# Starting credit of one on the buffer-release and completion semaphores of the attention and output stages

A Trainium2 kernel in raw Bass, reviewed for correctness before it was run.

## The reference

~~~python
import numpy as np
import jax
import jax.numpy as jnp
def _softmax(x, axis=-1):
    return jax.nn.softmax(x, axis=axis)
def _gelu(x):
    return jax.nn.gelu(x, approximate=True)
def _silu(x):
    return jax.nn.silu(x)
def _sigmoid(x):
    return jax.nn.sigmoid(x)
def _layernorm(x, axis=-1, eps=1e-05):
    m = jnp.mean(x, axis=axis, keepdims=True)
    v = jnp.var(x, axis=axis, keepdims=True)
    return (x - m) / jnp.sqrt(v + eps)
def _scatter_add(tgt, idx, src, axis=0):
    return tgt.at[idx].add(src)
def _segment_sum(src, seg, n):
    return jax.ops.segment_sum(src, seg, n)
kernel_name = 'mk_vit_tower_d1_tok_img768_r4_1faef9'
def setup_inputs(seed: int=0):
    np.random.seed(seed)
    _w = jnp.asarray
    def _rec_inputs():
        import jax
        import jax.numpy as jnp
        _rk = jax.random.key(seed)
        x = -0.000147625 + 0.999875 * jax.random.normal(jax.random.fold_in(_rk, 1), (64, 12, 224, 224), jnp.float32)
        return x
    x = _rec_inputs()
    def _L0_tok_setup():
        import jax, jax.numpy as jnp
        import numpy as np
        IMG = 224
        PATCH = 16
        EMBED = 192
        C = 12
        B = 64
        key = jax.random.key(seed)
        k1, k2 = jax.random.split(key)
        x = jax.random.normal(k1, (B, C, IMG, IMG), dtype=jnp.float32)
        channel_weights = jax.random.normal(k2, (C, EMBED), dtype=jnp.float32)
        return {'x': x, 'channel_weights': channel_weights}
    _L0_tok_all = _L0_tok_setup()
    _L0_tok_in = {k: v for k, v in _L0_tok_all.items() if k in ('channel_weights',)}
    del _L0_tok_all
    def _L0_attn_setup():
        import jax, jax.numpy as jnp
        import numpy as np
        key = jax.random.key(seed)
        ks = jax.random.split(key, 4)
        B, S, D = (8, 512, 192)
        lim = (6.0 / (D + D)) ** 0.5
        Z = jax.random.normal(ks[0], (B, S, D), dtype=jnp.float32)
        Wq = jax.random.uniform(ks[1], (D, D), dtype=jnp.float32, minval=-lim, maxval=lim)
        Wk = jax.random.uniform(ks[2], (D, D), dtype=jnp.float32, minval=-lim, maxval=lim)
        Wv = jax.random.uniform(ks[3], (D, D), dtype=jnp.float32, minval=-lim, maxval=lim)
        bq = jnp.zeros((D,), dtype=jnp.float32)
        bk = jnp.zeros((D,), dtype=jnp.float32)
        bv = jnp.zeros((D,), dtype=jnp.float32)
        return {'Z': Z, 'Wq': Wq, 'bq': bq, 'Wk': Wk, 'bk': bk, 'Wv': Wv, 'bv': bv}
    _L0_attn_all = _L0_attn_setup()
    _L0_attn_in = {k: v for k, v in _L0_attn_all.items() if k in ('Wq', 'bq', 'Wk', 'bk', 'Wv', 'bv')}
    del _L0_attn_all
    def _L0_ffn_setup():
        import jax, jax.numpy as jnp
        import numpy as np
        DIM = 192
        NUM_EXPERTS = 4
        NUM_HEADS = 12
        HEAD_DIM = DIM // NUM_HEADS
        MLP_HID = 4 * DIM
        FC1_OUT = MLP_HID + 3 * DIM
        FC2_IN = MLP_HID + DIM
        FC2_OUT = 2 * DIM
        CAP_FACTOR = 0.5
        LN_EPS = 1e-06
        key = jax.random.key(seed)
        ks = jax.random.split(key, 4)
        B, N = (8, 256)
        return {'x': jax.random.normal(ks[0], (B, N, DIM), jnp.float32), 'w_router': jax.random.normal(ks[1], (NUM_EXPERTS, DIM), jnp.float32) * 0.02, 'gamma1': jnp.ones((DIM,), jnp.float32), 'beta1': jnp.zeros((DIM,), jnp.float32), 'w1': jax.random.normal(ks[2], (FC1_OUT, DIM), jnp.float32) * 0.02, 'b1': jnp.zeros((FC1_OUT,), jnp.float32), 'w2': jax.random.normal(ks[3], (FC2_OUT, FC2_IN), jnp.float32) * 0.02, 'b2': jnp.zeros((FC2_OUT,), jnp.float32)}
    _L0_ffn_all = _L0_ffn_setup()
    _L0_ffn_in = {k: v for k, v in _L0_ffn_all.items() if k in ('w_router', 'gamma1', 'beta1', 'w1', 'b1', 'w2', 'b2')}
    del _L0_ffn_all
    return {'x': x, 'L0_tok_channel_weights': _L0_tok_in['channel_weights'], 'L0_attn_Wq': _L0_attn_in['Wq'], 'L0_attn_bq': _L0_attn_in['bq'], 'L0_attn_Wk': _L0_attn_in['Wk'], 'L0_attn_bk': _L0_attn_in['bk'], 'L0_attn_Wv': _L0_attn_in['Wv'], 'L0_attn_bv': _L0_attn_in['bv'], 'L0_ffn_w_router': _L0_ffn_in['w_router'], 'L0_ffn_gamma1': _L0_ffn_in['gamma1'], 'L0_ffn_beta1': _L0_ffn_in['beta1'], 'L0_ffn_w1': _L0_ffn_in['w1'], 'L0_ffn_b1': _L0_ffn_in['b1'], 'L0_ffn_w2': _L0_ffn_in['w2'], 'L0_ffn_b2': _L0_ffn_in['b2']}
def reference(x, L0_tok_channel_weights, L0_attn_Wq, L0_attn_bq, L0_attn_Wk, L0_attn_bk, L0_attn_Wv, L0_attn_bv, L0_ffn_w_router, L0_ffn_gamma1, L0_ffn_beta1, L0_ffn_w1, L0_ffn_b1, L0_ffn_w2, L0_ffn_b2):
    import jax
    import jax.numpy as jnp
    def _L0_tok_ref(x, channel_weights):
        import jax, jax.numpy as jnp
        import numpy as np
        IMG = 224
        PATCH = 16
        EMBED = 192
        C = 12
        B = 64
        Bb, Cc, H, W = x.shape
        K = PATCH
        n = H // K
        pooled = x.reshape(Bb, Cc, n, K, n, K).sum(axis=(3, 5))
        out = jnp.einsum('bcij,ce->bije', pooled, channel_weights)
        return out.reshape(Bb, n * n, EMBED)
    def _L0_attn_ref(Z, Wq, bq, Wk, bk, Wv, bv):
        import jax, jax.numpy as jnp
        import numpy as np
        D = Z.shape[-1]
        scale = 1.0 / D ** 0.5
        Q = jnp.einsum('bsd,ed->bse', Z, Wq) + bq
        K = jnp.einsum('bsd,ed->bse', Z, Wk) + bk
        V = jnp.einsum('bsd,ed->bse', Z, Wv) + bv
        scores = jnp.einsum('bqd,bkd->bqk', Q, K) * scale
        attn = jax.nn.softmax(scores, axis=-1)
        Z_hat = jnp.einsum('bqk,bkd->bqd', attn, V)
        return Z_hat
    def _L0_ffn_ref(x, w_router, gamma1, beta1, w1, b1, w2, b2):
        import jax, jax.numpy as jnp
        import numpy as np
        DIM = 192
        NUM_EXPERTS = 4
        NUM_HEADS = 12
        HEAD_DIM = DIM // NUM_HEADS
        MLP_HID = 4 * DIM
        FC1_OUT = MLP_HID + 3 * DIM
        FC2_IN = MLP_HID + DIM
        FC2_OUT = 2 * DIM
        CAP_FACTOR = 0.5
        LN_EPS = 1e-06
        B, N, C = x.shape
        E = NUM_EXPERTS
        cap = int(CAP_FACTOR * N)
        m = np.array([C // 2 ** (E - 1 - e) for e in range(E)])
        in_mask = (np.arange(C)[None, :] < m[:, None]).astype(np.float32)
        in_mask = jnp.asarray(in_mask)
        out_mask = jnp.concatenate([in_mask, in_mask], axis=-1)
        logits = jnp.einsum('bnc,ec->bne', x, w_router)
        probs = jax.nn.softmax(logits, axis=-1)
        gate, idx = jax.lax.top_k(jnp.swapaxes(probs, 1, 2), cap)
        dispatch = jax.nn.one_hot(idx, N, dtype=x.dtype)
        combine = dispatch * gate[..., None]
        mu = jnp.mean(x, -1, keepdims=True)
        var = jnp.var(x, -1, keepdims=True)
        y = (x - mu) * jax.lax.rsqrt(var + LN_EPS) * gamma1 + beta1
        xg = jnp.einsum('becn,bnd->becd', dispatch, y)
        xg = xg * in_mask[None, :, None, :]
        h = jnp.einsum('becd,fd->becf', xg, w1) + b1
        h = jnp.einsum('becn,becf->bnf', dispatch, h)
        x_mlp, x_qkv = (h[..., :MLP_HID], h[..., MLP_HID:])
        qkv = x_qkv.reshape(B, N, 3, NUM_HEADS, HEAD_DIM).transpose(2, 0, 3, 1, 4)
        q, k, v = (qkv[0], qkv[1], qkv[2])
        scale = HEAD_DIM ** (-0.5)
        attn = jax.nn.softmax(jnp.einsum('bhqd,bhkd->bhqk', q, k) * scale, axis=-1)
        x_attn = jnp.einsum('bhqk,bhkd->bhqd', attn, v)
        x_attn = x_attn.transpose(0, 2, 1, 3).reshape(B, N, C)
        x_mlp = jax.nn.gelu(x_mlp, approximate=False)
        y2 = jnp.concatenate([x_mlp, x_attn], axis=-1)
        yg = jnp.einsum('becn,bnf->becf', dispatch, y2)
        o = jnp.einsum('becf,of->beco', yg, w2) + b2
        o = o * out_mask[None, :, None, :]
        z = jnp.einsum('becn,beco->bno', combine, o)
        x_mlp2, x_attn2 = (z[..., :C], z[..., C:])
        return x + x_mlp2 + x_attn2
    h = _L0_tok_ref(x, L0_tok_channel_weights)
    h = h + _L0_attn_ref(_layernorm(h, axis=-1), L0_attn_Wq, L0_attn_bq, L0_attn_Wk, L0_attn_bk, L0_attn_Wv, L0_attn_bv)
    h = h + _L0_ffn_ref(_layernorm(h, axis=-1), L0_ffn_w_router, L0_ffn_gamma1, L0_ffn_beta1, L0_ffn_w1, L0_ffn_b1, L0_ffn_w2, L0_ffn_b2)
    return h
_drawn_inputs = setup_inputs
def setup_inputs(seed=0):
    import zlib
    import numpy as np
    out = dict(_drawn_inputs(seed))
    spreads = {'L0_attn_bq': (0.0, 0.8),
     'L0_attn_bk': (0.0, 2.0),
     'L0_attn_bv': (0.0, 2.0),
     'L0_ffn_gamma1': (1.0, 0.6),
     'L0_ffn_beta1': (0.0, 0.8),
     'L0_ffn_b1': (0.0, 0.8),
     'L0_ffn_b2': (0.0, 2.0)}
    factors = {'L0_attn_Wq': 8.0,
     'L0_attn_Wk': 8.0,
     'L0_attn_Wv': 8.0,
     'L0_ffn_w_router': 8.0,
     'L0_ffn_w1': 8.0,
     'L0_ffn_w2': 8.0}
    for name, (base, spread) in spreads.items():
        noise = np.random.default_rng([zlib.crc32(name.encode()), seed]).standard_normal(out[name].shape)
        drawn = base * np.exp(spread * noise) if base else spread * noise
        out[name] = jnp.asarray(drawn.astype(out[name].dtype))
    for name, factor in factors.items():
        out[name] = (out[name] * factor).astype(out[name].dtype)
    return out
~~~

## The kernel before

This version passed the check below.

Parts that the change does not touch are left out, as marked.

~~~python
from contextlib import ExitStack
import numpy as np
import concourse.bass as bass
from concourse import mybir
ALU = mybir.AluOpType
ACT = mybir.ActivationFunctionType
AX = mybir.AxisListType
F32 = mybir.dt.float32
F16 = mybir.dt.float16
C, SIDE, PATCH = 12, 224, 16
GRID = SIDE // PATCH
T = GRID * GRID
HT = T // 2
D = 192
DC = D // 2
E = 4
CAP = T // 2
H, DH = 12, 16
HID = 4 * D
F1 = HID + 3 * D
NF = HID // 128
Z = 2 * C + 1
ZS = Z + 1
U = E * ZS
GRP = 8
QUAD = 4
PAIR = 2
TILES = 3
PLANES = PAIR * C // TILES
PP = PLANES * GRID
XROW = PATCH * SIDE
NX = 3
NSTACK = 4
KS = 96
MISC = 4
W_LOADS = 20
NP = 4
REPLACED = -1.0
CONST = {}
_at = 0
for _name, _w in (("ident", 128), ("plane", TILES * PAIR * C), ("den", 128), ("mask8", 128), ("one13", 128),
                  ("mask4", 4 * 32 + 4 * 5), ("col8", GRP), ("col4", QUAD), ("rep25", 128), ("rep13", 128),
                  ("rep12", 24), ("mask2", 24), ("emask", 2 * E), ("last", U), ("rowsel", GRID), ("half", 16)):
    CONST[_name] = (_at, _w)
    _at += _w
NCONST = _at
def constants():
    c = np.zeros((128, NCONST), np.float32)
    def put(name, a):
        a = np.asarray(a, np.float32)
        at, w = CONST[name]
        c[: a.shape[0], at:at + w] = a.reshape(a.shape[0], w)
    p, q = np.arange(128)[:, None], np.arange(128)[None, :]
    put("ident", p == q)
    plane = np.zeros((PP, TILES, PAIR * C))
    for t in range(TILES):
        for r in range(PP):
            plane[r, t, t * PLANES + r // GRID] = 1
    put("plane", plane)
    put("den", (p // 32 == q // 32) & (p % 32 == DH))
# ... lines 61 to 198 left out
LINKS = {"norm1": 3, "shift1": 2, "stream": 3, "gates": 11, "choose": 10, "chosen": 0, "spread": 6, "residual": 0}
CHOOSE = (5, 5, 3)
# ... lines 201 to 205 left out
def bass_vit_tower(nc, x, cw, Wq, bq, Wk, bk, Wv, bv, w_router, gamma, beta, w1, b1, w2, b2, consts, out):
    B = x.shape[0]
    NG = B // GRP
# ... lines 209 to 213 left out
    with ctx:
        def sb(name, shape, dt=F32):
            return ctx.enter_context(nc.sbuf_tensor(name, shape, dt))
        def sem(name):
            return ctx.enter_context(nc.semaphore(name))
# ... lines 219 to 252 left out
        UT = sb("UT", [U, GRP, T])
# ... lines 254 to 260 left out
        shiftT = sb("shiftT", [6, 2, T], F16)
        late = sb("late", [HT, max(NP * 2 * T, 2 * GRP * U)])
        Pb = late[:, 0:NP * 2 * T].rearrange("p (n q t) -> p n q t", n=NP, q=2)
        u_tok = late[:, 0:2 * GRP * U].rearrange("p (n e z) -> p n e z", n=2 * GRP, e=E)
        oT = sb("oT", [128, 3, T])
# ... lines 266 to 269 left out
        WR = sb("WR", [128, 148])
        G4 = sb("G4", [128, QUAD, D])
        WI = sb("WI", [2 * C, 48])
        M = sb("M", [U, F1])
        w2T = sb("w2T", [128, NF + 3, D])
        banks = [ctx.enter_context(nc.psum_tensor(f"bank{b}", [128, 512], F32)) for b in range(8)]
# ... lines 276 to 278 left out
        qk_dram = nc.dram_tensor("qk_scratch", (2, 2, 2, 2, DC, T), F16, kind="Internal").ap()
# ... lines 280 to 294 left out
        G = scratch(Z, D)
# ... lines 296 to 308 left out
        RT = sb("RT", [DC, 2, E])
# ... lines 310 to 312 left out
        L = P1[0:DC, :, :, :].rearrange("p a b c -> p (a b c)")[:, 0:2 * U].rearrange("p (c e z) -> p c e z", c=2, e=E)
# ... lines 314 to 328 left out
        peak_full = [sem(f"peak_full{s}") for s in range(2)]
        peak_free = [sem(f"peak_free{s}") for s in range(2)]
        score_full = [sem(f"score_full{s}") for s in range(2)]
        score_free = [sem(f"score_free{s}") for s in range(2)]
        probs_used = [sem(f"probs_used{s}") for s in range(NP)]
        x_in = [sem(f"x_in{s}") for s in range(NX)]
        pooled, masked = sem("pooled"), sem("masked")
# ... lines 336 to 351 left out
        hi_ready, lo_ready = sem("hi_ready"), sem("lo_ready")
        qk_out = sem("qk_out")
        stack_in = [sem(f"stack_in{s}") for s in range(NSTACK)]
        vals_ready = sem("vals_ready")
        peaks_ready = sem("peaks_ready")
        shift_ready = sem("shift_ready")
        shift_in = [sem(f"shift_in{s}") for s in range(2)]
        oT_ready = sem("oT_ready")
        rden_ready, onT_ready = sem("rden_ready"), sem("onT_ready")
        gated, fin_ready = sem("gated"), sem("fin_ready")
        out_done = [sem(f"out_done{s}") for s in range(2)]
        link = sem("link")
        waited = sem("waited")
# ... lines 365 to 392 left out
        def settled(eng):
            eng.sem_inc(waited, 1)
        turns = []
        for m in range(3):
            turns.append(([(wa_in[:, m, o, DC * c:DC * c + DC], DC * (2 * c + o), DC, DC)
                           for c in range(2) for o in range(2)], wa_T[:, m, :, :].rearrange("p c e -> p (c e)")))
        turns.append(([(wr_in[:, DC * c:DC * c + DC], E * c, E, DC) for c in range(2)],
                      RT[:, :, :].rearrange("p c e -> p (c e)")))
        turns.append(([(cwc[:, DC * c:DC * c + DC], C * c, C, DC) for c in range(2)],
                      cwcT[:, :, :].rearrange("p c e -> p (c e)")))
        for c in range(2):
            for f0 in range(0, 11, 4):
                fs = range(f0, min(f0 + 4, 11))
                end = min(128 * (fs[-1] + 1), F1)
                turns.append(([(w1_in[0:min(128, F1 - 128 * f), f, DC * c:DC * c + DC], 128 * (f - f0),
                                min(128, F1 - 128 * f), DC) for f in fs], w1T[:, c, 128 * f0:end]))
        for f0 in range(0, NF + 3, 2):
            fs = range(f0, min(f0 + 2, NF + 3))
            turns.append(([(w2_pad[:, o, 128 * f:128 * f + 128], D * (f - f0) + DC * o, DC, 128)
                           for f in fs for o in range(2)],
                          w2T[:, f0:fs[-1] + 1, :].rearrange("p f o -> p (f o)")))
        turns.append(([(Gc[:, DC * c:DC * c + DC], Z * c, Z, DC) for c in range(2)],
                      GcT[:, :, :].rearrange("p c e -> p (c e)")))
        NT = len(turns)
        @block.sync
        def _(sp):
            sp.dma_start(cst[:, :], consts).then_inc(cst_in, 16)
            for m, w in enumerate((Wq, Wk, Wv)):
                sp.dma_start(wa_in[:, m, :, :], w.rearrange("(o p) d -> p o d", p=DC)).then_inc(w_in, 16)
            sp.dma_start(cw_in[:, :], cw).then_inc(w_in, 16)
            sp.dma_start(G[0:C, :], cw).then_inc(w_in, 16)
            sp.dma_start(G[2 * C:Z, :], bv.rearrange("(a d) -> a d", a=1)).then_inc(w_in, 16)
            for m, b in enumerate((bq, bk)):
                for c in range(2):
                    sp.dma_start(QKp[:, m, c, 12:13], b[DC * c:DC * c + DC].rearrange("(p a) -> p a", a=1)) \
                        .then_inc(w_in, 16)
            sp.dma_start(wr_in[:, :], w_router).then_inc(w_in, 16)
            for m, b in enumerate((gamma, beta)):
                for c in range(2):
                    sp.dma_start(gb[:, m, c:c + 1], b[DC * c:DC * c + DC].rearrange("(p a) -> p a", a=1)) \
                        .then_inc(w_in, 16)
            sp.dma_start(w1_in[:, 0:10, :], w1[0:1280, :].rearrange("(f p) d -> p f d", p=128)).then_inc(w_in, 16)
            sp.dma_start(w1_in[0:F1 - 1280, 10, :], w1[1280:F1, :]).then_inc(w_in, 16)
            sp.dma_start(w2_in[:, :, :], w2.rearrange("(o p) f -> p o f", p=DC)).then_inc(w_in, 16)
            sp.dma_start(b1_in, b1.rearrange("(a f) -> a f", a=1)).then_inc(w_in, 16)
            sp.dma_start(b2_in[:, 0:2, :], b2.rearrange("(a o f) -> a o f", a=1, o=2)).then_inc(w_in, 16)
            sp.wait_ge(su_act, 2)
            sp.dma_start(G[C:2 * C, :], Vp).then_inc(su_dma, 16)
            sp.wait_ge(turn_free, NT - 1)
            sp.wait_ge(su_dve, 4)
            sp.dma_start(w2T[DH:DH + 1, NF, :], b2_in[:, 2, :]).then_inc(bias_in, 16)
            def project(at, G_, dg, i):
                n_ = G_ * GRP + i
                sp.wait_ge(hi_ready, 2 * n_ + 2)
                sp.wait_ge(lo_ready, 2 * n_ + 2)
                sp.dma_start(qk_dram[i % 2].rearrange("m s c p t -> p (m s c) t"),
                             qk16[:, :, :, :, :].rearrange("p m s c t -> p (m s c) t")).then_inc(qk_out, 16)
                sp.wait_ge(qk_out, 16 * n_ + 16)
                s = i % NSTACK
                for blk, (qp, kp) in enumerate(((0, 0), (0, 1), (1, 0))):
                    for m, st, part in ((0, qs, qp), (1, ks, kp)):
                        sp.dma_start(st[DH * blk:DH * blk + DH, s, :, :],
                                     qk_dram[i % 2, m, part].rearrange("c (h d) t -> d (c h) t", d=DH)) \
                            .then_inc(stack_in[s], 16)
            def shift(at, G_, dg, i, part):
                n_ = G_ * GRP + i
                sp.wait_ge(shift_ready, 2 * n_ + part + 1)
                sp.dma_start(qs[KS:KS + 1, i % NSTACK, 6 * part:6 * part + 6, :],
                             shiftT[:, part, :]).then_inc(shift_in[part], 16)
            def fc2(at, G_, dg, i, k):
                if k == 3:
                    n_ = G_ * GRP + i
                    sp.wait_ge(fin_ready, n_ + 1)
                    sp.dma_start(out[bass.ds(n_, 1)].rearrange("a (h p) d -> p (a h) d", p=HT),
                                 fin[:, i % 2, :, :]).then_inc(out_done[i % 2], 16)
            run(sp, {"project": project, "shift": shift, "fc2": fc2})
            for s in range(2):
                sp.wait_ge(out_done[s], 16 * B // 2)
        @block.tensor
        def _(pe):
            pe.wait_ge(cst_in, 16)
            pe.wait_ge(w_in, 16 * W_LOADS)
            for n_, (parts, dst) in enumerate(turns):
                if n_ == 4:
                    pe.wait_ge(su_dve, 1)
                if n_ == 11:
                    pe.wait_ge(su_dve, 2)
                if n_ == NT - 1:
                    pe.wait_ge(turn_free, 5)
                    for m in range(2):
                        for c in range(2):
                            for d in range(2):
                                mm = pe.matmul(banks[0][0:DC, 12 * (2 * m + c):12 * (2 * m + c) + 12],
                                               wa_T[:, m, d, DC * c:DC * c + DC], cwcT[:, d, :],
                                               start=(d == 0), stop=(d == 1))
                    mm.then_inc(su_pe, 1)
                    for d in range(2):
                        mm = pe.matmul(banks[1][0:C, 0:D], cwcT[:, d, :], wa_T[:, 2, d, :],
                                       start=(d == 0), stop=(d == 1))
                    mm.then_inc(su_pe, 1)
                    pe.wait_ge(su_dve, 5)
                if n_ >= MISC:
# ... lines 495 to 643 left out
                    ps, full = ring(at, "hid", (dg, i, b))
                    for j in range(2):
                        f = 2 * b + j
                        mm = pe.matmul(ps[:, T * j:T * j + T], M[:, 128 * f:128 * f + 128], UT[:, i, :],
                                       start=True, stop=True)
                    mm.then_inc(full, 1)
            def project(at, G_, dg, i):
                for n_, m in enumerate("qk"):
                    ps, full = ring(at, m, (dg, i))
                    for c in range(2):
                        f = HID + D * n_ + DC * c
                        mm = pe.matmul(ps[0:DC, T * c:T * c + T], M[:, f:f + DC], UT[:, i, :],
                                       start=True, stop=True)
                    mm.then_inc(full, 1)
            def values(at, G_, dg, i):
                ps, full = ring(at, "values", (dg, i))
                for h in range(2):
                    mm = pe.matmul(ps[0:HT, D * h:D * h + D], UT[:, i, HT * h:HT * h + HT],
                                   M[:, HID + 2 * D:F1], start=True, stop=True)
                mm.then_inc(full, 1)
            def peak(at, G_, dg, i, h):
                s = h % 2
                if h == 0:
                    pe.wait_ge(stack_in[i % NSTACK], 96 * (2 * G_ + i // NSTACK + 1))
                pe.wait_ge(peak_free[s], 6 * (GRP * G_ + i) + h // 2)
                for q in range(2):
                    mm = pe.matmul(peak_ps[s][0:HT, T * q:T * q + T],
                                   qs[0:KS, i % NSTACK, h, HT * q:HT * q + HT], ks[0:KS, i % NSTACK, h, :],
                                   start=True, stop=True)
                mm.then_inc(peak_full[s], 1)
            def shift(at, G_, dg, i, part):
                ps, full = ring(at, "shift", (dg, i, part))
                pe.wait_ge(peaks_ready, 2 * (GRP * G_ + i) + part + 1)
                for q in range(2):
                    mm = pe.transpose(ps[0:6, HT * q:HT * q + HT], peaks[:, part, q, :], ident[0:HT, 0:HT])
                mm.then_inc(full, 1)
            def score(at, G_, dg, i, h):
                s = h % 2
                if h % 6 == 0:
                    pe.wait_ge(shift_in[h // 6], 16 * (GRP * G_ + i + 1))
                pe.wait_ge(score_free[s], 6 * (GRP * G_ + i) + h // 2)
                for k in range(2):
                    mm = pe.matmul(score_ps[s][0:HT, T * k:T * k + T],
                                   ks[:, i % NSTACK, h, HT * k:HT * k + HT], qs[:, i % NSTACK, h, :],
                                   start=True, stop=True)
                mm.then_inc(score_full[s], 1)
            def mix(at, G_, dg, i, h):
                slot, k = at.uses(("O", (dg, i, h // 4)))
                if h % 4 == 0:
                    pe.wait_ge(misc_free[slot], k)
                if h == 0:
                    pe.wait_ge(vals_ready, GRP * G_ + i + 1)
                pe.wait_ge(score_free[h % 2], 6 * (GRP * G_ + i) + h // 2 + 1)
                j = 32 * (h % 4)
                for q in range(2):
                    mm = pe.matmul(misc_ps[slot][j:j + 32, 0:T], vals[:, i % 2, q, h, :], Pb[:, h % NP, q, :],
                                   start=(q == 0), stop=(q == 1))
                mm.then_inc(probs_used[h % NP], 1)
                if h % 4 == 3:
                    pe.wait_ge(probs_used[h % NP], 3 * (GRP * G_ + i) + h // NP + 1)
                    pe.sem_inc(misc_full[slot], 1)
            def norm(at, G_, dg, i, c):
                ps, full = ring(at, "den", (dg, i, c))
                pe.wait_ge(oT_ready, 3 * (GRP * G_ + i) + c + 1)
                pe.matmul(ps[:, 0:T], const("den"), oT[:, c, :], start=True, stop=True).then_inc(full, 1)
            def fc2(at, G_, dg, i, k):
                slot, n_ = at.uses(("B", (dg, i)))
                if k == 0:
                    pe.wait_ge(misc_free[slot], n_)
                h, parts = k // 2, (range(0, NF) if k % 2 == 0 else range(NF, NF + 3))
                if k == 1:
                    pe.wait_ge(onT_ready, 3 * (GRP * G_ + i) + 3)
                for f in parts:
                    lhs = hid[:, i, f, HT * h:HT * h + HT] if f < NF else onT[:, f - NF, HT * h:HT * h + HT]
                    mm = pe.matmul(misc_ps[slot][0:HT, D * h:D * h + D], lhs, w2T[:, f, :],
                                   start=(f == 0), stop=(f == NF + 2))
                if k == 3:
                    mm.then_inc(misc_full[slot], 1)
            run(pe, {"tokens": tokens, "norm1": norm1, "first_max": first_max, "shift1": shift1,
                     "first_exp": first_exp, "first_mix": first_mix, "stream": stream, "gates": gates,
                     "chosen": chosen, "turn_u": turn_u, "residual": residual, "hidden": hidden,
                     "project": project, "values": values, "peak": peak, "shift": shift, "score": score,
                     "mix": mix, "norm": norm, "fc2": fc2})
        @block.scalar
        def _(act):
            for n_, (parts, dst) in enumerate(turns):
                if n_ == NT - 1:
                    act.wait_ge(su_pe, 1)
                    act.copy(QKp[:, :, :, 0:12], banks[0][0:DC, 0:48].rearrange("p (m c k) -> p m c k", m=2, c=2)) \
                        .then_inc(su_act, 1)
                    act.wait_ge(su_pe, 2)
                    act.copy(Vp, banks[1][0:C, 0:D]).then_inc(su_act, 1)
                act.wait_ge(turn_full, n_ + 1)
                rows_ = parts[0][3]
                cols = parts[-1][1] + parts[-1][2]
                act.copy(dst, misc_ps[n_ % MISC][0:rows_, 0:cols]).then_inc(turn_free, 1)
# ... lines 740 to 757 left out
            def tokens(at, G_, dg, m):
# ... lines 759 to 764 left out
                act.wait_ge(planes_out, 4 * G_ + m + 1)
                act.sem_inc(free, 1)
            def evac(dst, src, free, ready, n_):
                act.copy(dst, src).then_inc(ready, 1)
                act.wait_ge(ready, n_)
                act.sem_inc(free, 1)
            def norm1(at, G_, dg):
                ps, free = ring(at, "aT", (dg,))
# ... lines 773 to 781 left out
            def first_exp(at, G_, dg, i):
                ps, free = ring(at, "first_exp", (dg, i))
                act.activation(P1[:, i % 2, :, :].rearrange("p a b -> p (a b)"), ps[0:HT, 0:2 * T], ACT.Exp,
                               scale=float(D) ** -0.5).then_inc(P1_ready, 1)
                act.wait_ge(P1_ready, GRP * G_ + i + 1)
                act.sem_inc(free, 1)
            def stream(at, G_, dg, q):
                ps, free = ring(at, "uT", (dg, q))
                evac(uT[:, :], ps[:, 0:T], free, uT_ready, 2 * G_ + q + 1)
                ps, free = ring(at, "zT", (dg, q))
                evac(zT[:, q, :], ps[:, 0:T], free, zT_ready, 2 * G_ + q + 1)
            def gates(at, G_, dg):
                act.wait_ge(gates_in, G_ + 1)
                act.activation(soft[:, 1, :], soft[:, 0, :], ACT.Exp).then_inc(gates_exp, 1)
            def turn_u(at, G_, dg, i):
                ps, free = ring(at, "turn_u", (dg, i))
                evac(UT[:, i, :], ps[0:U, 0:T], free, UT_ready, GRP * G_ + i + 1)
            def hidden(at, G_, dg, i):
                for b in range(NF // 2):
                    ps, free = ring(at, "hid", (dg, i, b))
                    act.activation(hid[:, i, 2 * b:2 * b + 2, :].rearrange("p a b -> p (a b)"),
                                   ps[:, 0:2 * T], ACT.Gelu).then_inc(free, 1)
            def project(at, G_, dg, i):
                n_ = GRP * G_ + i
                act.wait_ge(qk_out, 16 * n_)
                for m in range(2):
                    slot, k = at.uses(("qk"[m], (dg, i)))
                    act.wait_ge(misc_full[slot], k + 1)
                    act.copy(qk16[:, m, 0, :, :].rearrange("p c t -> p (c t)"), misc_ps[slot][0:DC, 0:2 * T]) \
                        .then_inc(hi_ready, 1)
            def shift(at, G_, dg, i, part):
                n_ = GRP * G_ + i
                ps, free = ring(at, "shift", (dg, i, part))
                act.wait_ge(shift_in[part], 16 * n_)
                evac(shiftT[:, part, :], ps[0:6, 0:T], free, shift_ready, 2 * n_ + part + 1)
            def score(at, G_, dg, i, h):
                s = h % 2
                n_ = GRP * G_ + i
                act.wait_ge(score_full[s], 6 * n_ + h // 2 + 1)
                act.wait_ge(probs_used[h % NP], 3 * n_ + h // NP)
                act.activation(Pb[:, h % NP, :, :].rearrange("p a b -> p (a b)"), score_ps[s][0:HT, 0:2 * T],
                               ACT.Exp, scale=float(DH) ** -0.5).then_inc(score_free[s], 1)
            def mix(at, G_, dg, i, h):
                if h % 4 == 3:
                    c = h // 4
                    n_ = GRP * G_ + i
                    ps, free = ring(at, "O", (dg, i, c))
                    act.wait_ge(onT_ready, 3 * n_ + c)
                    evac(oT[:, c, :], ps[:, 0:T], free, oT_ready, 3 * n_ + c + 1)
            run(act, {"load": load, "tokens": tokens, "norm1": norm1, "shift1": shift1,
                      "first_exp": first_exp, "stream": stream, "gates": gates, "turn_u": turn_u,
                      "hidden": hidden, "project": project, "shift": shift, "score": score, "mix": mix})
        @block.vector
        def _(dve):
            dve.memset(qs[:, :, :, :], 0.0)
            dve.memset(vals[:, :, :, :, :], 1.0)
            dve.memset(z_tok[:, :, :, :], 0.0)
            dve.memset(a_tok[:, :, :, :], 0.0).then_inc(zeroed_dve, 1)
            dve.wait_ge(zeroed_dve, 1)
            dve.memset(a_tok[:, :, :, 12:14], 1.0)
            dve.memset(zs[:, :, :], 1.0)
            dve.memset(A_rep[:, :, :], 0.0)
            dve.memset(S_rep[:, :], 0.0)
            for s in range(MISC):
                pass
            dve.memset(w2_pad, 0.0).then_inc(zeroed_dve, 1)
            dve.wait_ge(zeroed_dve, 2)
            dve.wait_ge(w_in, 16 * W_LOADS)
            dve.wait_ge(cst_in, 16)
            k = 2
            def done(ins):
                nonlocal k
# ... lines 854 to 946 left out
            def shift1(at, G_, dg):
# ... lines 948 to 952 left out
                chain(at, dve.tensor_copy(x_tok[:, :, :, 12], a_tok[:, :, :, 12]))
                dve.sem_inc(x_ready, 1)
                linked("shift1", 2)
            def stream(at, G_, dg, q):
# ... lines 957 to 964 left out
                dve.wait_ge(z_ready, 2 * G_ + q + 1)
                dve.sem_inc(free, 1)
                ps, free = ring(at, "w2", (dg, q))
                v = ps[0:HT, 0:296].rearrange("p (h w) -> p h w", h=2)
# ... lines 969 to 983 left out
            def gates(at, G_, dg):
# ... lines 985 to 994 left out
                chain(at, dve.tensor_tensor(s0, s2, wide(red[:, 0, :]), ALU.subtract))
                dve.sem_inc(gates_in, 1)
                dve.tensor_copy(var[:, 6, :], var[:, 2, :])
                chain(at, dve.tensor_tensor(var[:, 4, :], var[:, 2, :], var[:, 2, :], ALU.mult))
# ... lines 999 to 1007 left out
                chain(at, dve.tensor_tensor(pr, s1, wide(red[:, 2, :]), ALU.mult))
                dve.sem_inc(prob_ready, 1)
                ps, free = ring(at, "gates", (dg,))
                chain(at, dve.tensor_copy(rows[:, :], ps[0:GRP * E, 0:T]))
                dve.sem_inc(free, 1)
                linked("gates", 11)
            def choose(at, G_, dg, part):
                for r in range(CHOOSE[part]):
                    settled(dve)
                    chain(at, dve.max(top8[:, :], rows[:, :]))
                    if part == 2 and r == CHOOSE[2] - 1:
                        chain(at, dve.memset(top8[:, CAP % 8:8], REPLACED))
                    settled(dve)
                    chain(at, dve.match_replace(rows[:, :], top8[:, :], rows[:, :], REPLACED))
                if part == 2:
                    chain(at, dve.tensor_scalar(rows[:, :], rows[:, :], 0.0, None, ALU.is_lt))
                    dve.sem_inc(sel_rows, 1)
                linked("choose", link_count(("choose", 0, part)))
            def chosen(at, G_, dg):
                ps, free = ring(at, "chosen", (dg,))
                dve.tensor_copy(sel[:, :, :].rearrange("p h w -> p (h w)"), ps[0:HT, 0:64]).then_inc(sel_ready, 1)
                dve.wait_ge(sel_ready, G_ + 1)
                dve.sem_inc(free, 1)
            def spread(at, G_, dg):
                sv = sel[:, :, :].rearrange("p h (i e) -> p (h i) e", e=E)
                pv = prob[:, :, :].rearrange("p h (i e) -> p (h i) e", e=E)
                n_ = 2 * GRP
                dve.wait_ge(sel_ready, G_ + 1)
                dve.wait_ge(gated, GRP * G_)
                chain(at, dve.tensor_tensor(cg[:, :, :], sv, pv, ALU.mult))
                chain(at, dve.tensor_copy(gate8[:, :, 4:8], cg[:, :, 3:4].broadcast_to([HT, n_, 4])))
                chain(at, dve.tensor_tensor(gate8[:, :, 2:4], cg[:, :, 2:3].broadcast_to([HT, n_, 2]),
                                            gate8[:, :, 4:6], ALU.add))
                chain(at, dve.tensor_tensor(gate8[:, :, 1:2], cg[:, :, 1:2], gate8[:, :, 2:3], ALU.add))
                chain(at, dve.tensor_tensor(gate8[:, :, 0:1], cg[:, :, 0:1], gate8[:, :, 1:2], ALU.add))
                chain(at, dve.tensor_tensor(zs[:, :, 0:Z], z_tok[:, :, :, 0:Z].rearrange("p h i c -> p (h i) c"),
                                            var[:, 7, :].unsqueeze(2).broadcast_to([HT, n_, Z]), ALU.mult))
                for e in range(E):
                    last = dve.tensor_tensor(u_tok[:, :, e, :], zs[:, :, :],
                                             sv[:, :, e:e + 1].broadcast_to([HT, n_, ZS]), ALU.mult)
                last.then_inc(u_ready, 1)
                linked("spread", 6)
            def residual(at, G_, dg, i):
                ps, free = ring(at, "residual", (dg, i))
                if i == 0:
                    dve.wait_ge(fin_ready, GRP * G_)
                for h in range(2):
                    last = dve.tensor_scalar(resid[:, i, h, :], ps[0:HT, D * h:D * h + D],
                                             var[:, 5, GRP * h + i:GRP * h + i + 1], lg[:, h, i, 4:5],
                                             ALU.mult, ALU.add)
                last.then_inc(free, 1)
                if i == GRP - 1:
                    slot, k_ = at.uses(("residual", (dg, i)))
                    dve.wait_ge(misc_free[slot], k_ + 1)
                    dve.sem_inc(resid_ready, 1)
            def project(at, G_, dg, i):
                for m in range(2):
                    slot, k_ = at.uses(("qk"[m], (dg, i)))
                    n_ = 2 * (GRP * G_ + i) + m + 1
                    dve.wait_ge(hi_ready, n_)
                    dve.tensor_tensor(qk16[:, m, 1, :, :].rearrange("p c t -> p (c t)"),
                                      misc_ps[slot][0:DC, 0:2 * T],
                                      qk16[:, m, 0, :, :].rearrange("p c t -> p (c t)"),
                                      ALU.subtract).then_inc(lo_ready, 1)
                    dve.wait_ge(lo_ready, n_)
                    dve.sem_inc(misc_free[slot], 1)
            def values(at, G_, dg, i):
                ps, free = ring(at, "values", (dg, i))
                for h in range(2):
                    last = dve.tensor_copy(vals[:, i % 2, h, :, 0:DH],
                                           ps[0:HT, D * h:D * h + D].rearrange("p (h d) -> p h d", d=DH))
                last.then_inc(vals_ready, 1)
                dve.wait_ge(vals_ready, GRP * G_ + i + 1)
                dve.sem_inc(free, 1)
            def peak(at, G_, dg, i, h):
                s = h % 2
                n_ = 6 * (GRP * G_ + i) + h // 2 + 1
                dve.wait_ge(peak_full[s], n_)
                dve.tensor_reduce(peaks[:, h // 6, :, h % 6],
                                  peak_ps[s][0:HT, 0:2 * T].rearrange("p (q k) -> p q k", q=2),
                                  AX.X, ALU.max, negate=True).then_inc(peak_free[s], 1)
                if h % 6 == 5:
                    dve.wait_ge(peak_free[s], n_)
                    dve.sem_inc(peaks_ready, 1)
            def norm(at, G_, dg, i, c):
                n_ = 3 * (GRP * G_ + i) + c
                ps, free = ring(at, "den", (dg, i, c))
                dve.wait_ge(onT_ready, n_)
                dve.reciprocal(rden[:, c, :], ps[:, 0:T]).then_inc(rden_ready, 1)
                dve.wait_ge(rden_ready, n_ + 1)
                dve.sem_inc(free, 1)
            def fc2(at, G_, dg, i, k_):
                if k_ == 3:
                    n_ = GRP * G_ + i
                    ps, free = ring(at, "B", (dg, i))
                    dve.wait_ge(out_done[i % 2], 16 * (GRP // 2 * G_ + i // 2))
                    for h in range(2):
                        last = dve.tensor_tensor(
                            fin[:, i % 2, h, :].rearrange("p (s w) -> p s w", s=8),
                            ps[0:HT, D * h:D * h + D].rearrange("p (s w) -> p s w", s=8),
                            gate8[:, GRP * h + i, :].unsqueeze(2).broadcast_to([HT, 8, D // 8]), ALU.mult)
                    last.then_inc(gated, 1)
                    dve.wait_ge(gated, n_ + 1)
                    dve.sem_inc(free, 1)
            run(dve, {"pool": pool, "tokens": tokens, "norm1": norm1, "first_max": first_max,
                      "shift1": shift1, "stream": stream, "gates": gates, "choose": choose,
                      "chosen": chosen, "spread": spread, "residual": residual, "project": project,
                      "values": values, "peak": peak, "norm": norm, "fc2": fc2})
        @block.gpsimd
        def _(pool_e):
            gp = pool_e
            gp.memset(ks[:, :, :, :], 0.0).then_inc(gp_in, 1)
            gp.wait_ge(gp_in, 1)
            gp.memset(ks[KS:KS + 1, :, :, :], 1.0).then_inc(zeroed, 1)
            gp.wait_ge(zeroed, 1)
            gp.wait_ge(cst_in, 16)
            def pool(at, G_, dg, m):
                gp.wait_ge(planes_out, 4 * G_ + m)
                for t in range(TILES):
                    gp.wait_ge(pooled, 12 * G_ + TILES * m + t + 1)
                    last = gp.tensor_tensor(
                        spread_p[:, t, :, :],
                        psums[:, m % 2, t, :].unsqueeze(1).broadcast_to([PP, GRID, GRID]),
                        const("rowsel", PP).unsqueeze(2).broadcast_to([PP, GRID, GRID]), ALU.mult)
                last.then_inc(masked, 1)
            def rsqrt(G_, n_):
                gp.wait_ge(dve_pow, 3 * G_ + n_)
                gp.tensor_tensor(var[:, 2, :], var[:, 1, :], const("half", HT), ALU.pow).then_inc(gp_pow, 1)
            def norm1(at, G_, dg):
                rsqrt(G_, 1)
            def gates(at, G_, dg):
                rsqrt(G_, 2)
                rsqrt(G_, 3)
            def mask_image(at, G_, dg, i, second):
                if i == 0:
                    gp.wait_ge(tT_ready, 2 * G_ + second + 1)
                if i >= 2:
                    slot, k_ = at.uses((("first_max", "first_exp")[second], (dg, i - 2)))
                    gp.wait_ge(misc_full[slot], k_ + 1)
                settled(gp)
                gp.tensor_scalar(tm[:, i % 2, :], tT[:, :], const("col8")[:, i:i + 1], 1.0, ALU.mult, ALU.mult) \
                    .then_inc(tm_ready, 1)
            def first_max(at, G_, dg, i):
                mask_image(at, G_, dg, i, 0)
            def first_exp(at, G_, dg, i):
                mask_image(at, G_, dg, i, 1)
            def norm(at, G_, dg, i, c):
                n_ = 3 * (GRP * G_ + i) + c
                gp.wait_ge(rden_ready, n_ + 1)
                gp.wait_ge(gated, GRP * G_ + i)
                gp.tensor_tensor(onT[:, c, :], oT[:, c, :], rden[:, c, :], ALU.mult).then_inc(onT_ready, 1)
            def fc2(at, G_, dg, i, k_):
                if k_ == 3:
                    n_ = GRP * G_ + i
                    gp.wait_ge(gated, n_ + 1)
                    gp.wait_ge(resid_ready, G_ + 1)
                    gp.tensor_tensor(fin[:, i % 2, :, :], fin[:, i % 2, :, :], resid[:, i, :, :], ALU.add) \
                        .then_inc(fin_ready, 1)
            run(gp, {"pool": pool, "norm1": norm1, "gates": gates, "first_max": first_max,
                     "first_exp": first_exp, "norm": norm, "fc2": fc2})
_INS = ["x", "L0_tok_channel_weights", "L0_attn_Wq", "L0_attn_bq", "L0_attn_Wk", "L0_attn_bk", "L0_attn_Wv",
        "L0_attn_bv", "L0_ffn_w_router", "L0_ffn_gamma1", "L0_ffn_beta1", "L0_ffn_w1", "L0_ffn_b1",
        "L0_ffn_w2", "L0_ffn_b2"]
def kernel(**inputs):
    import concourse.bacc as _bacc
    from concourse.bass_utils import run_bass_kernel_spmd as _run
    nc = _bacc.Bacc("TRN2", target_bir_lowering=False, num_devices=1)
    arrays, args = {}, []
    for name in _INS:
        a = np.ascontiguousarray(inputs[name])
        arrays[f"in_{name}_dram"] = a
        args.append(nc.dram_tensor(f"in_{name}_dram", a.shape, mybir.dt.from_np(a.dtype), kind="ExternalInput").ap())
    arrays["in_consts_dram"] = constants()
    args.append(nc.dram_tensor("in_consts_dram", (128, NCONST), F32, kind="ExternalInput").ap())
    shape = (inputs["x"].shape[0], T, D)
    args.append(nc.dram_tensor("out_0_dram", shape, F32, kind="ExternalOutput").ap())
    bass_vit_tower(nc, *args)
    r = _run(nc, [arrays], core_ids=[0])
    return r.results[0]["out_0_dram"]
~~~

## The change

The change gives sixteen semaphores a base value of one instead of zero. The sync engine raises each of them by `ONE` before its first DMA, and every wait on those semaphores asks for `ONE` more. The first use of each buffer then waits for an explicit credit rather than for a count of zero. Scheduling, data movement and arithmetic are meant to stay as they were.

~~~diff
--- before.py
+++ after.py
@@ -32,8 +32,9 @@
 NX = 3
 NSTACK = 4
 KS = 96
 MISC = 4
+ONE = 1
 W_LOADS = 20
 NP = 4
 REPLACED = -1.0
 CONST = {}
@@ -415,8 +416,10 @@
                       GcT[:, :, :].rearrange("p c e -> p (c e)")))
         NT = len(turns)
         @block.sync
         def _(sp):
+            for s in [*peak_free, *score_free, *probs_used, *shift_in, *out_done, qk_out, gated, onT_ready, fin_ready]:
+                sp.sem_inc(s, ONE)
             sp.dma_start(cst[:, :], consts).then_inc(cst_in, 16)
             for m, w in enumerate((Wq, Wk, Wv)):
                 sp.dma_start(wa_in[:, m, :, :], w.rearrange("(o p) d -> p o d", p=DC)).then_inc(w_in, 16)
             sp.dma_start(cw_in[:, :], cw).then_inc(w_in, 16)
@@ -446,9 +449,9 @@
                 sp.wait_ge(hi_ready, 2 * n_ + 2)
                 sp.wait_ge(lo_ready, 2 * n_ + 2)
                 sp.dma_start(qk_dram[i % 2].rearrange("m s c p t -> p (m s c) t"),
                              qk16[:, :, :, :, :].rearrange("p m s c t -> p (m s c) t")).then_inc(qk_out, 16)
-                sp.wait_ge(qk_out, 16 * n_ + 16)
+                sp.wait_ge(qk_out, 16 * n_ + 16 + ONE)
                 s = i % NSTACK
                 for blk, (qp, kp) in enumerate(((0, 0), (0, 1), (1, 0))):
                     for m, st, part in ((0, qs, qp), (1, ks, kp)):
                         sp.dma_start(st[DH * blk:DH * blk + DH, s, :, :],
@@ -461,14 +464,14 @@
                              shiftT[:, part, :]).then_inc(shift_in[part], 16)
             def fc2(at, G_, dg, i, k):
                 if k == 3:
                     n_ = G_ * GRP + i
-                    sp.wait_ge(fin_ready, n_ + 1)
+                    sp.wait_ge(fin_ready, n_ + 1 + ONE)
                     sp.dma_start(out[bass.ds(n_, 1)].rearrange("a (h p) d -> p (a h) d", p=HT),
                                  fin[:, i % 2, :, :]).then_inc(out_done[i % 2], 16)
             run(sp, {"project": project, "shift": shift, "fc2": fc2})
             for s in range(2):
-                sp.wait_ge(out_done[s], 16 * B // 2)
+                sp.wait_ge(out_done[s], 16 * B // 2 + ONE)
         @block.tensor
         def _(pe):
             pe.wait_ge(cst_in, 16)
             pe.wait_ge(w_in, 16 * W_LOADS)
@@ -664,9 +667,9 @@
             def peak(at, G_, dg, i, h):
                 s = h % 2
                 if h == 0:
                     pe.wait_ge(stack_in[i % NSTACK], 96 * (2 * G_ + i // NSTACK + 1))
-                pe.wait_ge(peak_free[s], 6 * (GRP * G_ + i) + h // 2)
+                pe.wait_ge(peak_free[s], 6 * (GRP * G_ + i) + h // 2 + ONE)
                 for q in range(2):
                     mm = pe.matmul(peak_ps[s][0:HT, T * q:T * q + T],
                                    qs[0:KS, i % NSTACK, h, HT * q:HT * q + HT], ks[0:KS, i % NSTACK, h, :],
                                    start=True, stop=True)
@@ -679,10 +682,10 @@
                 mm.then_inc(full, 1)
             def score(at, G_, dg, i, h):
                 s = h % 2
                 if h % 6 == 0:
-                    pe.wait_ge(shift_in[h // 6], 16 * (GRP * G_ + i + 1))
-                pe.wait_ge(score_free[s], 6 * (GRP * G_ + i) + h // 2)
+                    pe.wait_ge(shift_in[h // 6], 16 * (GRP * G_ + i + 1) + ONE)
+                pe.wait_ge(score_free[s], 6 * (GRP * G_ + i) + h // 2 + ONE)
                 for k in range(2):
                     mm = pe.matmul(score_ps[s][0:HT, T * k:T * k + T],
                                    ks[:, i % NSTACK, h, HT * k:HT * k + HT], qs[:, i % NSTACK, h, :],
                                    start=True, stop=True)
@@ -692,16 +695,16 @@
                 if h % 4 == 0:
                     pe.wait_ge(misc_free[slot], k)
                 if h == 0:
                     pe.wait_ge(vals_ready, GRP * G_ + i + 1)
-                pe.wait_ge(score_free[h % 2], 6 * (GRP * G_ + i) + h // 2 + 1)
+                pe.wait_ge(score_free[h % 2], 6 * (GRP * G_ + i) + h // 2 + 1 + ONE)
                 j = 32 * (h % 4)
                 for q in range(2):
                     mm = pe.matmul(misc_ps[slot][j:j + 32, 0:T], vals[:, i % 2, q, h, :], Pb[:, h % NP, q, :],
                                    start=(q == 0), stop=(q == 1))
                 mm.then_inc(probs_used[h % NP], 1)
                 if h % 4 == 3:
-                    pe.wait_ge(probs_used[h % NP], 3 * (GRP * G_ + i) + h // NP + 1)
+                    pe.wait_ge(probs_used[h % NP], 3 * (GRP * G_ + i) + h // NP + 1 + ONE)
                     pe.sem_inc(misc_full[slot], 1)
             def norm(at, G_, dg, i, c):
                 ps, full = ring(at, "den", (dg, i, c))
                 pe.wait_ge(oT_ready, 3 * (GRP * G_ + i) + c + 1)
@@ -711,9 +714,9 @@
                 if k == 0:
                     pe.wait_ge(misc_free[slot], n_)
                 h, parts = k // 2, (range(0, NF) if k % 2 == 0 else range(NF, NF + 3))
                 if k == 1:
-                    pe.wait_ge(onT_ready, 3 * (GRP * G_ + i) + 3)
+                    pe.wait_ge(onT_ready, 3 * (GRP * G_ + i) + 3 + ONE)
                 for f in parts:
                     lhs = hid[:, i, f, HT * h:HT * h + HT] if f < NF else onT[:, f - NF, HT * h:HT * h + HT]
                     mm = pe.matmul(misc_ps[slot][0:HT, D * h:D * h + D], lhs, w2T[:, f, :],
                                    start=(f == 0), stop=(f == NF + 2))
@@ -802,32 +805,32 @@
                     act.activation(hid[:, i, 2 * b:2 * b + 2, :].rearrange("p a b -> p (a b)"),
                                    ps[:, 0:2 * T], ACT.Gelu).then_inc(free, 1)
             def project(at, G_, dg, i):
                 n_ = GRP * G_ + i
-                act.wait_ge(qk_out, 16 * n_)
+                act.wait_ge(qk_out, 16 * n_ + ONE)
                 for m in range(2):
                     slot, k = at.uses(("qk"[m], (dg, i)))
                     act.wait_ge(misc_full[slot], k + 1)
                     act.copy(qk16[:, m, 0, :, :].rearrange("p c t -> p (c t)"), misc_ps[slot][0:DC, 0:2 * T]) \
                         .then_inc(hi_ready, 1)
             def shift(at, G_, dg, i, part):
                 n_ = GRP * G_ + i
                 ps, free = ring(at, "shift", (dg, i, part))
-                act.wait_ge(shift_in[part], 16 * n_)
+                act.wait_ge(shift_in[part], 16 * n_ + ONE)
                 evac(shiftT[:, part, :], ps[0:6, 0:T], free, shift_ready, 2 * n_ + part + 1)
             def score(at, G_, dg, i, h):
                 s = h % 2
                 n_ = GRP * G_ + i
                 act.wait_ge(score_full[s], 6 * n_ + h // 2 + 1)
-                act.wait_ge(probs_used[h % NP], 3 * n_ + h // NP)
+                act.wait_ge(probs_used[h % NP], 3 * n_ + h // NP + ONE)
                 act.activation(Pb[:, h % NP, :, :].rearrange("p a b -> p (a b)"), score_ps[s][0:HT, 0:2 * T],
                                ACT.Exp, scale=float(DH) ** -0.5).then_inc(score_free[s], 1)
             def mix(at, G_, dg, i, h):
                 if h % 4 == 3:
                     c = h // 4
                     n_ = GRP * G_ + i
                     ps, free = ring(at, "O", (dg, i, c))
-                    act.wait_ge(onT_ready, 3 * n_ + c)
+                    act.wait_ge(onT_ready, 3 * n_ + c + ONE)
                     evac(oT[:, c, :], ps[:, 0:T], free, oT_ready, 3 * n_ + c + 1)
             run(act, {"load": load, "tokens": tokens, "norm1": norm1, "shift1": shift1,
                       "first_exp": first_exp, "stream": stream, "gates": gates, "turn_u": turn_u,
                       "hidden": hidden, "project": project, "shift": shift, "score": score, "mix": mix})
@@ -1032,9 +1035,9 @@
                 sv = sel[:, :, :].rearrange("p h (i e) -> p (h i) e", e=E)
                 pv = prob[:, :, :].rearrange("p h (i e) -> p (h i) e", e=E)
                 n_ = 2 * GRP
                 dve.wait_ge(sel_ready, G_ + 1)
-                dve.wait_ge(gated, GRP * G_)
+                dve.wait_ge(gated, GRP * G_ + ONE)
                 chain(at, dve.tensor_tensor(cg[:, :, :], sv, pv, ALU.mult))
                 chain(at, dve.tensor_copy(gate8[:, :, 4:8], cg[:, :, 3:4].broadcast_to([HT, n_, 4])))
                 chain(at, dve.tensor_tensor(gate8[:, :, 2:4], cg[:, :, 2:3].broadcast_to([HT, n_, 2]),
                                             gate8[:, :, 4:6], ALU.add))
@@ -1049,9 +1052,9 @@
                 linked("spread", 6)
             def residual(at, G_, dg, i):
                 ps, free = ring(at, "residual", (dg, i))
                 if i == 0:
-                    dve.wait_ge(fin_ready, GRP * G_)
+                    dve.wait_ge(fin_ready, GRP * G_ + ONE)
                 for h in range(2):
                     last = dve.tensor_scalar(resid[:, i, h, :], ps[0:HT, D * h:D * h + D],
                                              var[:, 5, GRP * h + i:GRP * h + i + 1], lg[:, h, i, 4:5],
                                              ALU.mult, ALU.add)
@@ -1086,29 +1089,29 @@
                 dve.tensor_reduce(peaks[:, h // 6, :, h % 6],
                                   peak_ps[s][0:HT, 0:2 * T].rearrange("p (q k) -> p q k", q=2),
                                   AX.X, ALU.max, negate=True).then_inc(peak_free[s], 1)
                 if h % 6 == 5:
-                    dve.wait_ge(peak_free[s], n_)
+                    dve.wait_ge(peak_free[s], n_ + ONE)
                     dve.sem_inc(peaks_ready, 1)
             def norm(at, G_, dg, i, c):
                 n_ = 3 * (GRP * G_ + i) + c
                 ps, free = ring(at, "den", (dg, i, c))
-                dve.wait_ge(onT_ready, n_)
+                dve.wait_ge(onT_ready, n_ + ONE)
                 dve.reciprocal(rden[:, c, :], ps[:, 0:T]).then_inc(rden_ready, 1)
                 dve.wait_ge(rden_ready, n_ + 1)
                 dve.sem_inc(free, 1)
             def fc2(at, G_, dg, i, k_):
                 if k_ == 3:
                     n_ = GRP * G_ + i
                     ps, free = ring(at, "B", (dg, i))
-                    dve.wait_ge(out_done[i % 2], 16 * (GRP // 2 * G_ + i // 2))
+                    dve.wait_ge(out_done[i % 2], 16 * (GRP // 2 * G_ + i // 2) + ONE)
                     for h in range(2):
                         last = dve.tensor_tensor(
                             fin[:, i % 2, h, :].rearrange("p (s w) -> p s w", s=8),
                             ps[0:HT, D * h:D * h + D].rearrange("p (s w) -> p s w", s=8),
                             gate8[:, GRP * h + i, :].unsqueeze(2).broadcast_to([HT, 8, D // 8]), ALU.mult)
                     last.then_inc(gated, 1)
-                    dve.wait_ge(gated, n_ + 1)
+                    dve.wait_ge(gated, n_ + 1 + ONE)
                     dve.sem_inc(free, 1)
             run(dve, {"pool": pool, "tokens": tokens, "norm1": norm1, "first_max": first_max,
                       "shift1": shift1, "stream": stream, "gates": gates, "choose": choose,
                       "chosen": chosen, "spread": spread, "residual": residual, "project": project,
@@ -1153,14 +1156,14 @@
                 mask_image(at, G_, dg, i, 1)
             def norm(at, G_, dg, i, c):
                 n_ = 3 * (GRP * G_ + i) + c
                 gp.wait_ge(rden_ready, n_ + 1)
-                gp.wait_ge(gated, GRP * G_ + i)
+                gp.wait_ge(gated, GRP * G_ + i + ONE)
                 gp.tensor_tensor(onT[:, c, :], oT[:, c, :], rden[:, c, :], ALU.mult).then_inc(onT_ready, 1)
             def fc2(at, G_, dg, i, k_):
                 if k_ == 3:
                     n_ = GRP * G_ + i
-                    gp.wait_ge(gated, n_ + 1)
+                    gp.wait_ge(gated, n_ + 1 + ONE)
                     gp.wait_ge(resid_ready, G_ + 1)
                     gp.tensor_tensor(fin[:, i % 2, :, :], fin[:, i % 2, :, :], resid[:, i, :, :], ALU.add) \
                         .then_inc(fin_ready, 1)
             run(gp, {"pool": pool, "norm1": norm1, "gates": gates, "first_max": first_max,
~~~

## The check

The check is the build for the chip, then a run in the instruction-level simulator with its race detector on. The run must end, and the outputs must be finite and agree with the reference within bounds. The ways it can end:

A. it passes
B. a data race: two accesses to the same memory (SBUF, PSUM or DRAM) that nothing orders, a PSUM bank conflict among them
C. a semaphore race: a wait that different increments can meet, or an increment or clear that is not ordered with a wait and can change what the wait sees
D. deadlock or hang: instructions wait on each other for ever, whether the build finds the cycle, the simulator stops, or the run times out
E. NaN or inf turns up in an output or on the way
F. wrong values: finite, but they differ from the reference by more than the check allows
G. a read of memory that was never written or still holds another tile's data, or an access out of bounds
H. the build refuses the kernel: no space, an operand or instruction that the hardware rules do not allow, or a check of the builder such as low-precision accumulation
I. the chip stops the program with an error

## The review, before the run

**What can break.** A wait left at its old value passes one increment early and can open a race. A wait shifted on a semaphore that was not seeded can hang. A seed not ordered against the regular increments could satisfy the wrong wait.

**Coverage.** The seed list holds `peak_free` 2, `score_free` 2, `probs_used` 4, `shift_in` 2, `out_done` 2, and `qk_out`, `gated`, `onT_ready`, `fin_ready`, which is sixteen. Every visible wait on these carries `ONE`:
- SP: `qk_out`, `fin_ready`, final `out_done`.
- PE: `peak_free`, `shift_in`, `score_free` twice, `probs_used`, `onT_ready`.
- ACT: `qk_out`, `shift_in`, `probs_used`, `onT_ready`.
- DVE: `gated` twice, `fin_ready`, `peak_free`, `onT_ready`, `out_done`.
- GpSimd: `gated` twice.

No wait on an unseeded semaphore was shifted. `misc_free`, `stack_in`, `hi_ready`, `score_full` and `rden_ready` keep their values.

**Seed before regular increments.**
- `peak_free[s]`: DVE's first increment needs `peak_full[s]`. PE raises that only after waiting for 1, which only SP can supply.
- `score_free[s]`: ACT increments after `score_full`, behind the same kind of PE wait.
- `probs_used[r]`: ACT waits for 1 at h = r before writing `Pb`. PE's `mix` increment follows that write.
- `gated`: DVE waits for 1 in `spread` before its first increment. GpSimd's `norm` for image 0 also waits for 1, and no DVE increment can come before `onT` is full.
- `onT_ready`: DVE waits for 1 before the first reciprocal, and GpSimd increments only after `rden_ready`.
- `fin_ready`: DVE waits for 1 before `residual`, and GpSimd adds only after `resid_ready`.
- `qk_out`, `shift_in`, `out_done`: SP seeds them, then issues the DMAs itself in program order.

No wait can therefore be met by two alternative increments.

**Counts.**
- `peak_free[1]` after h = 5 of image 0: 1 + 3 = 4. DVE waits for `n_ + ONE` = 3 + 1.
- `probs_used[3]` at h = 3: 1 + 1 = 2, and PE waits for 0 + 0 + 1 + 1.
- `onT_ready` at `fc2` of image 0: 1 + 3 = 4, and PE waits for 4.
- `out_done[s]` at the end: 1 + 16·32 = 513. `16 * B // 2 + ONE` parses as 512 + 1.
- `qk_out` after image n: 16(n+1) + 1, exactly SP's wait. ACT's reuse of `qk16` needs 16n + 1.

**DMA semaphores, the least trusted place.** `qk_out`, `shift_in` and `out_done` now mix an engine increment of 1 with DMA increments of 16. The Trainium skill's page "DMA: Bandwidth & Descriptors" advises a dedicated semaphore that is zero at first DMA use, with waits on multiples of 16. The danger is a partial completion filling the count.

Here the first completed DMA needs 17, which is the seed plus all sixteen parts; fifteen parts give only 16. A later DMA cannot fill the gap:
- The next `qk_out` DMA follows SP's own full wait.
- The next `shift_in` DMA follows ACT's wait for 16n + 1.
- The next `out_done` DMA of a slot follows DVE's wait before `fin` is rewritten.

The shift is therefore sound, unless the builder enforces that advice literally.

**Liveness.** All seeds come before any SP wait, so no cycle includes them.

**Reuse.** `Pb`, `onT`, `oT`, `fin`, `resid`, `gate8`, `qk16` and `shiftT` keep the same effective thresholds as before. The aliasing of `u_tok` and `Pb` in `late` still rests on `gated` reaching all earlier images.

**Build.** `sem_inc` is already used on other engines. `ONE` is a module constant, and every listed name is defined before the block. The waits stay affine in `G_`.

**Numerics, shapes and memory.** No operand, tile or operation changes.

**Remaining doubt.** An unshown section could wait on a seeded semaphore without the shift. The producers and consumers of all sixteen sit in the shown stages, and the earlier stages use ring, link and `planes_out` semaphores.

Chances: A 87%, B 3%, C 4%, D 2%, E 0.5%, F 0.5%, G 0.5%, H 2%, I 0.5%.

Forecast: A.

## The result

The version passed the check.

## Which parts matter

Each of these was run through the same check:

- the change without its part at lines 465 to 684 (from `sp.wait_ge(fin_ready, n_ + 1)`) of the kernel before: failed with a data race ("PsumBankConflict: PSUM bank conflict (core 0): DVE READ(bank2) and the earlier PE WRITE(bank2) both use PSUM bank 2, partitions 0-31, and nothing orders them: the earlier instruction is PE instruction #247 and engine DVE is only synchronized with PE instructions through #243. Two engines may not access one 2048-byte PSUM bank within the same 32-partition quadrant at the same time, reads included and whether or not their bytes overlap (here partitions 0-97 on PE and 0-97 on DVE): the bank is one single-ported RAM per partition and the hardware does not ar")
- the change without its part at lines 696 to 806 (from `pe.wait_ge(score_free[h % 2], 6 * (GRP * G_ + i) + h // 2 + 1)`) of the kernel before: failed with a semaphore race ("SemaphoreRace: Activation (I-4931) waits for semaphore $162 qk_out >= 16, which can be met part-way through SP (I-107) (incremented it to 17): on hardware the wait may pass before all of it has landed.")
- the change without its part at lines 1036 to 1095 (from `dve.wait_ge(gated, GRP * G_)`) of the kernel before: failed with a data race ("RaceCondition: Single-core race (core 0) / READ(peaks) without proper synchronization with prior op WRITE(peaks) which is DVE instruction #277, but this READ is only synchronized with DVE instructions through #276. / Prior Instruction I-7373 : DVE TensorReduce wait:S[peak_full1]>=R[DVE_tmp_7368] out=[dt.float32@peaks_set+5:[[24, 98], [6, 2]]] in=[dt.float32@bank3_set:[[512, 98], [196, 2], [1, 196]]] op=AluOpType.max axis=AxisListType.X negate=True  update:S[peak_free1]++1")

## Why

The change holds because seed and thresholds moved together. SP raises sixteen semaphores with `sp.sem_inc(s, ONE)`, and every shown wait on them asks for `ONE` more. The effective thresholds are those of the version before. Three runs with a group of shifted waits left out, seeds kept, show what one increment too few does.

**Peak banks.** PE waits with `pe.wait_ge(peak_free[s], 6 * (GRP * G_ + i) + h // 2 + ONE)`. For image 0 at h = 2 that is 2: the seed plus DVE's reduce of h = 0. Without `ONE` it is 1, which the seed alone meets, so PE may write the bank again while DVE still reads it. The run without that group failed with "PsumBankConflict: PSUM bank conflict (core 0): DVE READ(bank2) and the earlier PE WRITE(bank2)". PE #247 is four past #243. At two matmuls per peak, that distance fits two heads ahead, if no other PE instruction lies between. The same group holds SP's `fin_ready` and final `out_done` waits and PE's `shift_in` and first `score_free` waits. What each of those does alone was not run.

**`qk16` reuse.** ACT waits with `act.wait_ge(qk_out, 16 * n_ + ONE)`. At `n_` = 1 that is 17, the seed plus all 16 of the first DMA. Without `ONE` it is 16, which seed plus 15 parts reach. The run reported `qk_out >= 16`, "which can be met part-way through SP (I-107) (incremented it to 17)". The same group holds both shifted waits of PE's `mix` and `onT_ready` in PE's `fc2`. Those alone were not run. By count, `mix` of image 0 at h = 0 would wait for `score_free[0]` at 1, which the seed meets before ACT has written `Pb`.

**Peaks on DVE itself.** `dve.wait_ge(peak_free[s], n_ + ONE)` holds back `peaks_ready` until DVE's own last reduce is done. For image 0 and h = 5, `n_` is 3 and the full count 1 + 3 = 4. Without `ONE` the count 1 + 2 passes before the h = 5 reduce has finished. The run failed on `READ(peaks)` against a TensorReduce with output offset 5 and `peak_full1`. Offset 5 is `h % 6 == 5`, and h = 5 has s = 1. The same group holds `gated` in `spread`, `fin_ready` in `residual` and `onT_ready` in DVE's `norm`. Those alone were not run.

**Order of the seeds.** They are the first statements of the sync block, before any wait of SP, so they cannot take part in a cycle. Each regular increment lies behind a wait that needs the seed, or is a DMA that SP issues after it. Past the seed, `peak_free` rises only after `peak_full`, which PE raises after waiting for at least 1. Past the seed, `gated` and `fin_ready` rise only after DVE has waited for 1 in `spread` and `residual`.

**End of the run.** `16 * B // 2 + ONE` is 513 for B = 64: the seed plus 32 DMAs of 16.

Not settled by any run: the removal of the seeds, which by count would leave PE's first `peak_free` wait at 1 with nobody to raise it; SP's own `qk_out` wait; ACT's `shift_in`, `probs_used` and `onT_ready` waits; DVE's `out_done` and second `gated` wait; and GpSimd's two `gated` waits. By the same counting each of these waits would pass one increment early without its part; whether another wait would cover for it was not tested.

## On a chip

The Trainium skill's page "DMA: Bandwidth & Descriptors" says that a DMA semaphore must be 0 at its first DMA use and that waits should be for multiples of 16. `qk_out`, `shift_in` and `out_done` now start at 1 and are waited on at values such as 17, so the kernel departs from that rule. The simulator accepted this, and nothing shown settles how a chip treats it.

## The review in hindsight

The forecast was right. The deciding steps were the list of every visible wait beside the seed list, and the DMA count: "the seed plus all sixteen parts; fifteen parts give only 16". The run without the group that holds ACT's `qk_out` part failed on exactly that count.

The check of `peak_free[1]` at h = 5, where "DVE waits for `n_ + ONE` = 3 + 1", is likewise the place that broke in the run without the group that holds this wait. The review also closed the order of seed against regular increments for each family of semaphores, which is what ruled out a wait that either could meet. Its remaining doubt about unshown waits was fair; the pass shows that no such wait did harm in this check.

## What to carry to other kernels

When a semaphore's starting value moves, list every wait on it on every engine, an engine's waits on its own increments included. Each must move by the same amount, since after a raise one left behind passes early by that amount. On a semaphore counted by DMAs, a base of 1 makes a wait for 16 passable at 15 of 16 parts, and it departs from the rule of 0 at the first DMA use, so for a chip keep the base of such a semaphore at 0. Check too that the starting increment comes before every regular one and before any wait of the engine that gives it.
